# A change to a kernel

A Trainium2 kernel in Tile for eight cores. Each change is traced through the code before it is run; then its result is given, and at the end why.

## The inputs

From the reference program:

~~~python
kernel_name = 'mk_perceiver_d1_seqx_r8_58e566'
~~~

The reference program's inputs, by name, type and shape, before any split over the cores:

~~~text
x: bfloat16 [32, 64, 256]
ctx_2048: bfloat16 [32, 1601, 256]
L0_xattn_wq: bfloat16 [256, 256]
L0_xattn_bq: bfloat16 [256]
L0_xattn_wkv: bfloat16 [512, 256]
L0_xattn_bkv: bfloat16 [512]
L0_xattn_wp: bfloat16 [256, 256]
L0_xattn_bp: bfloat16 [256]
L0_attn_x_proj_w: bfloat16 [160, 256]
L0_attn_dt_proj_w: bfloat16 [256, 128]
L0_attn_dt_proj_b: bfloat16 [256]
L0_attn_A_log: bfloat16 [256, 16]
L0_attn_D_param: bfloat16 [256]
L0_ffn_gate_w: bfloat16 [64, 256]
L0_ffn_w_gate: bfloat16 [64, 96, 256]
L0_ffn_w_up: bfloat16 [64, 96, 256]
L0_ffn_w_down: bfloat16 [64, 256, 96]
~~~

## The kernel

This version passes the check below. Lines that stand in the diff are not repeated here, as marked.

~~~python
import numpy as np
import ml_dtypes
import concourse.bass as bass
import concourse.tile as tile
from concourse import mybir
BF = mybir.dt.bfloat16
F32 = mybir.dt.float32
AF = mybir.ActivationFunctionType
OP = mybir.AluOpType
AX = mybir.AxisListType
PSUM = bass.MemoryType.PSUM
MAGIC = 12582912.0
KEYS = 1601
KT = 13
def input_shard_spec():
    return {
        "x": (("core_a", "core_b", "hbm"), None, None),
        "ctx_2048": (("core_a", "core_b", "hbm"), None, None),
    }
def _consts():
    p = np.arange(128)
    ident = np.eye(128)
    mask4 = ((p[:, None] // 16) % 4 == np.arange(4)[None, :])
    red = (p[:, None] % 8 == np.arange(8)[None, :])
    tri = (p[:, None] < p[None, :])
    c = np.concatenate([ident, mask4, red, tri], axis=1).astype(np.float32)
    return c.astype(ml_dtypes.bfloat16)
def kernel(tc, ins, outs):
    nc = tc.nc
# ... lines 30 to 82 stand in the diff
        nc.sync.dma_start_transpose(dtpT[:], P["attn_dt_proj_w"][:, :])
        gwT = cp.tile([128, 2, 64], BF, name="gwT")
        nc.sync.dma_start_transpose(gwT[:], P["ffn_gate_w"][:, :])
        wgT = cp.tile([128, 2, 6144], BF, name="wgT")
        wuT = cp.tile([128, 2, 6144], BF, name="wuT")
        wdT = cp.tile([128, 2, 48, 128], BF, name="wdT")
        wg_f = P["ffn_w_gate"].rearrange("e f d -> (e f) d")
# ... lines 90 to 96 stand in the diff
            if s == 2:
                nc.sync.dma_start_transpose(wdT[:, 0], wdN[:].rearrange("d e f -> d (e f)"))
                wdN = load_wd(1)
# ... lines 100 to 124 stand in the diff
                    q[:].rearrange("p (h a d) -> p h a d", h=2, d=16), y[:].rearrange("p (a h d) -> p h a d", h=2, d=16),
# ... lines 126 to 197 stand in the diff
            nc.gpsimd.memset(vt[i][:, :, :, 16:17], 1.0)
        def kproj(b, c0, t):
            n = min(512, KEYS - c0)
            ps = misc([128, 512])
            for k in range(2):
                nc.tensor.matmul(
                    ps[:, :n], wkvT[:, k, t * 128 : (t + 1) * 128], cT[b][:, k, c0 : c0 + n], start=(k == 0), stop=(k == 1)
                )
            nc.vector.tensor_copy(kts[b % 2][:, t, c0 : c0 + n], ps[:, :n])
        def vproj(b, k0):
            v_ = vt[b % 2]
            ps = misc([128, 2, 256])
            nk = min(2, KT - k0)
            for i in range(nk):
                kn = min(128, KEYS - (k0 + i) * 128)
                for k in range(2):
                    nc.tensor.matmul(
                        ps[:kn, i, :], cT[b][:, k, (k0 + i) * 128 : (k0 + i) * 128 + kn], wkvT[:, k, 256:512], start=(k == 0), stop=(k == 1)
                    )
            if nk == 2:
                nc.vector.tensor_copy(v_[:, k0 : k0 + 2, :, 0:16], ps[:].rearrange("p i (h d) -> p i h d", d=16))
            else:
                nc.vector.tensor_copy(v_[:kn, k0, :, 0:16], ps[:kn, 0, :].rearrange("p (h d) -> p h d", d=16))
        def kv_units(b):
            u = []
            for c in range(4):
                u += [(kproj, b, c * 512, 0), (kproj, b, c * 512, 1), (vproj, b, 4 * c)]
# ... lines 225 to 232 stand in the diff
                for r in range(2):
                    nc.tensor.matmul(
                        s[:kn, r, t, :],
                        kt_[64 * r : 64 * r + 64, t, k * 128 : k * 128 + kn],
# ... lines 237 to 250 stand in the diff
        x2 = [cp.tile([128, 256], F32, name=f"x2_{p}") for p in range(2)]
        o_tok = [cp.tile([128, 2, 8, 16], F32, name=f"o_tok{p}") for p in range(2)]
        def normalize(b, o_ps):
            j = b % 2
            rec = wp_.tile([128, 8], F32, name="rec", tag="rec")
            for h2 in range(2):
                r = slice(64 * h2, 64 * h2 + 64)
                nc.vector.reciprocal(rec[r], o_ps[r, :, 16 + 17 * h2])
                nc.vector.tensor_tensor(
# ... lines 260 to 348 stand in the diff
            transpose2(x3, x3T[:])
            lg = misc([128, 64])
            for k in range(2):
                nc.tensor.matmul(lg[:], x3T[:, k, :], gwT[:, k, :], start=(k == 0), stop=(k == 1))
            ls = wp_.tile([128, 64], F32, name="ls", tag="ls")
            nc.vector.tensor_copy(ls[:], lg[:])
            m8 = wp_.tile([128, 8], F32, name="m8", tag="m8")
            nc.vector.max(m8[:], ls[:])
            rep = wp_.tile([128, 64], F32, name="rep", tag="rep")
            nc.vector.match_replace(rep[:], m8[:], ls[:], -3.0e38)
            mk = wp_.tile([128, 64], F32, name="mk", tag="mk")
            nc.vector.tensor_tensor(mk[:], rep[:], ls[:], OP.not_equal)
            nm = wp_.tile([128, 1], F32, name="nm", tag="nm")
            nc.vector.tensor_scalar(nm[:], m8[:, 0:1], -1.0, None, OP.mult)
            ex = wp_.tile([128, 64], F32, name="ex", tag="ex")
            es_ = wp_.tile([128, 1], F32, name="es", tag="es")
            nc.scalar.activation(ex[:], ls[:], AF.Exp, bias=nm[:], accum_out=es_[:])
            rs = wp_.tile([128, 1], F32, name="rs", tag="rs")
            nc.vector.reciprocal(rs[:], es_[:])
            w = wp_.tile([128, 64], BF, name="w", tag="w")
            nc.vector.scalar_tensor_tensor(w[:], ex[:], rs[:], mk[:], OP.mult, OP.mult)
            wps = misc([64, 128], BF)
            nc.tensor.transpose(wps[:], w[:], ident)
            wT = wp_.tile([64, 128], BF, name="wT", tag="wT")
            nc.vector.tensor_copy(wT[:], wps[:])
            return x3T, wT
        def moe(p, x3T, wT):
            acc = ap_.tile([128, 512], F32, name="acc", tag="acc")
            for c in range(12):
                gu = sp.tile([128, 2, 4, 128], F32, name="gu", tag="s")
                for i in range(4):
                    f0 = (c * 4 + i) * 128
                    for m, wt in enumerate((wgT, wuT)):
                        for k in range(2):
                            nc.tensor.matmul(gu[:, m, i, :], wt[:, k, f0 : f0 + 128], x3T[:, k, :], start=(k == 0), stop=(k == 1))
                wr = misc([128, 4, 128])
                for i in range(4):
                    f0 = (c * 4 + i) * 128
                    nc.tensor.matmul(wr[:, i, :], sel_e[:].rearrange("p e f -> p (e f)")[:, f0 : f0 + 128], wT[:], start=True, stop=True)
                sg = lp.tile([128, 4, 128], BF, name="sg", tag="sg", bufs=3)
                nc.scalar.activation(sg[:], gu[:, 0], AF.Silu)
                h1 = lp.tile([128, 4, 128], BF, name="h1", tag="h1", bufs=3)
                nc.vector.tensor_tensor(h1[:], gu[:, 1], sg[:], OP.mult)
                h2 = lp.tile([128, 4, 128], BF, name="h2", tag="h2", bufs=3)
                nc.vector.tensor_tensor(h2[:], wr[:], h1[:], OP.mult)
                for i in range(4):
# ... lines 395 to 421 stand in the diff
            inc = cc.remote_dma_broadcast_einops(every[:], fin[:].rearrange("p t d -> p (t d)"), remote_sem=recv, repeat="R p f -> S p R f")
            cc.wait_inc(recv, inc, acquire=[every[:]])
        of = out.rearrange("(r t b) l d -> r t (b l) d", r=8, t=2)
        for t in range(2):
            nc.sync.dma_start(of[:, t].rearrange("r p d -> p r d"), every[:, :, t * 256 : (t + 1) * 256])
~~~

## The check

Each version is built for the chip and then run in the instruction-level simulator with its race detector on. The run must end, and the outputs must be finite and agree with the reference within bounds. A version can fail by a data race, a semaphore race, a deadlock, NaN or inf, wrong values, a read of memory that it has not written, or a refusal by the build. The simulator fills memory that was never written with NaN and refuses most reads of bytes that still belong to an earlier tile. Tile gives a tile its slot at its first write; tiles of one tag take their slots in the order in which the code first writes them, while other ready work may be reordered; a deadlock over slots is found when the kernel is built. The race detector takes semaphore waits and drains, with what follows from them, as order. Queue order serves between TensorE's matmuls and transposes, except in the row-tile case below; on another engine it does not order a compute instruction's write after an earlier compute instruction's read, whatever the distance. It also counts as data races, when nothing orders them, two engines on one PSUM bank and 32-partition quadrant, reads included; two matmuls from different row tiles of one tiling mode into one bank and quadrant; and two Pool instructions in which different Q7 cores both read or both write the same 16 partitions, the cores being counted from each operand's start partition. A wait on an engine's compute instruction covers its earlier compute instructions. Most reads of SBUF or PSUM bytes last written under another tensor's name are refused, padding included.

## Change 1, to the kernel above

~~~diff
--- before.py
+++ after.py
@@ -30,53 +30,57 @@
     P = {k.replace("L0_", ""): v for k, v in ins.items()}
     out = outs[0]
     from contextlib import ExitStack
+    from itertools import chain, zip_longest
+    def zip_gens(*gens):
+        for _ in zip_longest(*gens):
+            yield
     es = ExitStack()
     with es:
         ec = es.enter_context
         cp = ec(tc.tile_pool(name="const", bufs=1))
         wp_ = ec(tc.tile_pool(name="work", bufs=2))
-        att_cm = tc.tile_pool(name="att", bufs=1)
-        atp = att_cm.__enter__()
+        atp = ec(tc.tile_pool(name="att", bufs=1))
+        lp = ec(tc.tile_pool(name="late", bufs=2))
         sp = ec(tc.tile_pool(name="spsum", bufs=2, space=PSUM))
-        mp = ec(tc.tile_pool(name="mpsum", bufs=3, space=PSUM))
-        ap_ = ec(tc.tile_pool(name="apsum", bufs=1, space=PSUM))
+        mp = ec(tc.tile_pool(name="mpsum", bufs=2, space=PSUM))
+        ap_ = ec(tc.tile_pool(name="apsum", bufs=2, space=PSUM))
         def misc(shape, dt=F32):
             return mp.tile(shape, dt, name="misc", tag="misc")
         x_t = cp.tile([128, 2, 256], BF, name="x_t")
         for p in range(2):
             nc.sync.dma_start(x_t[:, p, :], P["x"][2 * p : 2 * p + 2].rearrange("b l d -> (b l) d"))
         wq_n = cp.tile([128, 2, 256], BF, name="wq_n")
-        nc.scalar.dma_start(wq_n[:], P["xattn_wq"].rearrange("(t p) d -> p t d", p=128))
+        nc.sync.dma_start(wq_n[:], P["xattn_wq"].rearrange("(t p) d -> p t d", p=128))
         cst_d = nc.inline_tensor(_consts(), name="cst_tab")
         cst = cp.tile([128, 268], BF, name="cst")
-        nc.scalar.dma_start(cst[:], cst_d[:, :])
+        nc.sync.dma_start(cst[:], cst_d[:, :])
         ident = cst[:, 0:128]
         red = cst[:, 132:140]
         tri = cst[:, 140:268]
         mask4 = cp.tile([128, 4], F32, name="mask4")
         nc.vector.tensor_copy(mask4[:], cst[:, 128:132])
         lastk = cp.tile([4, 256], BF, name="lastk")
-        nc.scalar.dma_start(lastk[:], P["ctx_2048"][:, 1600, :])
+        nc.sync.dma_start(lastk[:], P["ctx_2048"][:, 1600, :])
         wkvT = cp.tile([128, 2, 512], BF, name="wkvT")
         nc.sync.dma_start_transpose(wkvT[:], P["xattn_wkv"][:, :])
         cT = [atp.tile([128, 2, 1616], BF, name=f"cT{b}") for b in range(4)]
         for b in range(4):
             nc.sync.dma_start_transpose(cT[b][:, :, 0:1600], P["ctx_2048"][b, 0:1600, :])
         wp_n = cp.tile([128, 2, 256], BF, name="wp_n")
-        nc.scalar.dma_start(wp_n[:], P["xattn_wp"].rearrange("(t p) d -> p t d", p=128))
+        nc.gpsimd.dma_start(wp_n[:], P["xattn_wp"].rearrange("(t p) d -> p t d", p=128))
         col = cp.tile([128, 4, 2], BF, name="col")
         with nc.allow_non_contiguous_dma("small vectors"):
-            nc.scalar.dma_start(col[:, 0, :], P["xattn_bq"].rearrange("(t p) -> p t", p=128))
-            nc.scalar.dma_start(col[:, 1, :], P["attn_dt_proj_b"].rearrange("(t p) -> p t", p=128))
-            nc.scalar.dma_start(col[:, 2, :], P["attn_D_param"].rearrange("(t p) -> p t", p=128))
+            nc.gpsimd.dma_start(col[:, 0, :], P["xattn_bq"].rearrange("(t p) -> p t", p=128))
+            nc.gpsimd.dma_start(col[:, 1, :], P["attn_dt_proj_b"].rearrange("(t p) -> p t", p=128))
+            nc.gpsimd.dma_start(col[:, 2, :], P["attn_D_param"].rearrange("(t p) -> p t", p=128))
         colf = cp.tile([128, 4, 2], F32, name="colf")
         nc.vector.tensor_copy(colf[:, 0:3, :], col[:, 0:3, :])
         bv_b = cp.tile([128, 256], BF, name="bv_b")
-        nc.scalar.dma_start(bv_b[:], P["xattn_bkv"][256:512].partition_broadcast(128))
+        nc.gpsimd.dma_start(bv_b[:], P["xattn_bkv"][256:512].partition_broadcast(128))
         bp_b = cp.tile([128, 256], BF, name="bp_b")
-        nc.scalar.dma_start(bp_b[:], P["xattn_bp"][0:256].partition_broadcast(128))
+        nc.gpsimd.dma_start(bp_b[:], P["xattn_bp"][0:256].partition_broadcast(128))
         alog = cp.tile([128, 2, 16], BF, name="alog")
-        nc.scalar.dma_start(alog[:], P["attn_A_log"].rearrange("(t p) n -> p t n", p=128))
+        nc.gpsimd.dma_start(alog[:], P["attn_A_log"].rearrange("(t p) n -> p t n", p=128))
         xpT = cp.tile([128, 2, 160], BF, name="xpT")
         nc.sync.dma_start_transpose(xpT[:], P["attn_x_proj_w"][:, :])
         dtpT = cp.tile([128, 1, 256], BF, name="dtpT")
@@ -90,7 +94,7 @@
         wu_f = P["ffn_w_up"].rearrange("e f d -> (e f) d")
         def load_wd(t):
             wdN = cp.tile([128, 64, 96], BF, name="wdN", tag="wdN")
-            nc.scalar.dma_start(wdN[:], P["ffn_w_down"][:, t * 128 : (t + 1) * 128, :].rearrange("e d f -> d e f"))
+            nc.gpsimd.dma_start(wdN[:], P["ffn_w_down"][:, t * 128 : (t + 1) * 128, :].rearrange("e d f -> d e f"))
             return wdN
         wdN = load_wd(0)
         for s in range(4):
@@ -100,25 +104,25 @@
             nc.sync.dma_start_transpose(wgT[:, :, s * 1536 : (s + 1) * 1536], wg_f[s * 1536 : (s + 1) * 1536, :])
             nc.sync.dma_start_transpose(wuT[:, :, s * 1536 : (s + 1) * 1536], wu_f[s * 1536 : (s + 1) * 1536, :])
         nc.sync.dma_start_transpose(wdT[:, 1], wdN[:].rearrange("d e f -> d (e f)"))
-        def layernorm(src, rows, name):
+        def layernorm(src, name, r=slice(0, 128)):
             st = wp_.tile([128, 6], F32, name=f"st_{name}", tag="st")
             mv = wp_.tile([128, 2], F32, name=f"mv_{name}", tag="mv")
-            nc.vector.bn_stats(st[:], src)
-            nc.vector.bn_aggr(mv[:], st[:])
+            nc.vector.bn_stats(st[r], src)
+            nc.vector.bn_aggr(mv[r], st[r])
             ve = wp_.tile([128, 1], F32, name=f"ve_{name}", tag="ve")
-            nc.gpsimd.tensor_scalar(ve[:], mv[:, 1:2], 1e-5, None, OP.add)
-            nc.gpsimd.tensor_tensor(mv[:, 1:2], ve[:], mhalf[:], OP.pow)
+            nc.vector.tensor_scalar(ve[r], mv[r, 1:2], 1e-5, None, OP.add)
+            nc.gpsimd.tensor_tensor(mv[r, 1:2], ve[r], mhalf[r], OP.pow)
             return mv
-        def quant(src, name, dq, perm=False):
+        def quant(src, name, dq, perm=False, r=slice(0, 128)):
             am = wp_.tile([128, 1], F32, name=f"am_{name}", tag="am")
-            nc.vector.tensor_reduce(am[:], src, AX.X, OP.max, apply_absolute_value=True)
+            nc.vector.tensor_reduce(am[r], src, AX.X, OP.max, apply_absolute_value=True)
             s = wp_.tile([128, 1], F32, name=f"s_{name}", tag="qs")
-            nc.vector.tensor_scalar(s[:], am[:], 1.0 / 127.0, 1e-8, OP.mult, OP.max)
+            nc.vector.tensor_scalar(s[r], am[r], 1.0 / 127.0, 1e-8, OP.mult, OP.max)
             inv = wp_.tile([128, 1], F32, name=f"inv_{name}", tag="qinv")
-            nc.vector.reciprocal(inv[:], s[:])
+            nc.vector.reciprocal(inv[r], s[r])
             y = wp_.tile([128, 256], F32, name=f"y_{name}", tag="qy")
-            nc.vector.tensor_scalar(y[:], src, inv[:], 127.0, OP.mult, OP.min)
-            nc.vector.tensor_scalar(y[:], y[:], -127.0, MAGIC, OP.max, OP.add)
+            nc.vector.tensor_scalar(y[r], src, inv[r], MAGIC, OP.mult, OP.add)
+            nc.vector.tensor_scalar(y[r], y[r], MAGIC + 127.0, MAGIC - 127.0, OP.min, OP.max)
             q = wp_.tile([128, 256], BF, name=f"q_{name}", tag="qq")
             if perm:
                 nc.vector.tensor_scalar(
@@ -126,72 +130,87 @@
                     MAGIC, s[:], OP.subtract, OP.mult,
                 )
             elif dq:
-                nc.vector.tensor_scalar(q[:], y[:], MAGIC, s[:], OP.subtract, OP.mult)
+                nc.vector.tensor_scalar(q[r], y[r], MAGIC, s[r], OP.subtract, OP.mult)
             else:
-                nc.vector.tensor_scalar(q[:], y[:], MAGIC, None, OP.subtract)
+                nc.vector.tensor_scalar(q[r], y[r], MAGIC, None, OP.subtract)
             return q, s
-        def transpose2(src, dst):
-            ps = misc([128, 2, 128], BF)
-            for t in range(2):
-                nc.tensor.transpose(ps[:, t, :], src[:, t * 128 : (t + 1) * 128], ident)
+        def transpose2(src, dst, r=slice(0, 128)):
+            n = r.stop - r.start
+            ps = misc([128, 2, n], BF)
+            for t in range(2):
+                nc.tensor.transpose(ps[:, t, :], src[r, t * 128 : (t + 1) * 128], ident[r, r])
             nc.vector.tensor_copy(dst, ps[:])
         mhalf = cp.tile([128, 1], F32, name="mhalf")
         nc.gpsimd.memset(mhalf[:], -0.5)
         xdT = cp.tile([128, 2, 256], BF, name="xdT")
         wqT = cp.tile([128, 2, 256], BF, name="wqT")
-        for p in range(2):
-            mv = layernorm(x_t[:, p, :], 128, f"x{p}")
+        wpT = cp.tile([128, 2, 256], BF, name="wpT")
+        qbd = atp.tile([128, 2, 4, 4, 64], BF, name="qbd")
+        xbp = cp.tile([128, 2, 256], F32, name="xbp")
+        def x_side(p):
+            mv = layernorm(x_t[:, p, :], f"x{p}")
             xn = wp_.tile([128, 256], F32, name="xn", tag="xn")
             nc.vector.tensor_scalar(xn[:], x_t[:, p, :], mv[:, 0:1], mv[:, 1:2], OP.subtract, OP.mult)
+            yield
             q, _ = quant(xn[:], f"x{p}", True)
+            yield
             transpose2(q, xdT[:, :, p * 128 : (p + 1) * 128])
-            q, _ = quant(wq_n[:, p, :], f"wq{p}", True)
-            transpose2(q, wqT[:, :, p * 128 : (p + 1) * 128])
-        lastT = misc([128, 2, 4], BF)
-        for t in range(2):
-            nc.tensor.transpose(lastT[:, t, :], lastk[:, t * 128 : (t + 1) * 128], ident[0:4, 0:4])
-        for b in range(4):
-            nc.vector.tensor_copy(cT[b][:, :, 1600:1601], lastT[:, :, b : b + 1])
-        qbd = atp.tile([128, 2, 4, 4, 64], BF, name="qbd")
-        for t in range(2):
-            ps = misc([128, 256])
+            yield
+        def w_side(src, dst, name, perm):
+            for p in range(2):
+                q, _ = quant(src[:, p, :], f"{name}{p}", True, perm=perm)
+                yield
+                transpose2(q, dst[:, :, p * 128 : (p + 1) * 128])
+                yield
+        def q_side(p):
+            for t in range(2):
+                ps = misc([128, 128])
+                for k in range(2):
+                    nc.tensor.matmul(
+                        ps[:], wqT[:, k, t * 128 : (t + 1) * 128], xdT[:, k, p * 128 : (p + 1) * 128], start=(k == 0), stop=(k == 1)
+                    )
+                qs = wp_.tile([128, 128], BF, name="qs", tag="qs_")
+                nc.vector.tensor_scalar(qs[:], ps[:], colf[:, 0, t : t + 1], None, OP.add)
+                for h in range(4):
+                    nc.vector.tensor_scalar(
+                        qbd[:, t, 2 * p : 2 * p + 2, h, :], qs[:].rearrange("p (b q) -> p b q", b=2), mask4[:, h : h + 1], None, OP.mult
+                    )
+                yield
+        def last_keys():
+            lastT = misc([128, 2, 4], BF)
+            for t in range(2):
+                nc.tensor.transpose(lastT[:, t, :], lastk[:, t * 128 : (t + 1) * 128], ident[0:4, 0:4])
+            for b in range(4):
+                nc.vector.tensor_copy(cT[b][:, :, 1600:1601], lastT[:, :, b : b + 1])
+        def run(*gens):
+            for g in gens:
+                for _ in g:
+                    pass
+        asel = cp.tile([128, 2, 16, 16, 8], BF, name="asel")
+        diagD = cp.tile([128, 2, 128], BF, name="diagD")
+        rsel = cp.tile([128, 16, 16, 8], BF, name="rsel")
+        xbc = cp.tile([128, 2, 2, 16, 8], BF, name="xbc")
+        def scan_consts():
+            for p in range(2):
+                nc.gpsimd.tensor_tensor(xbp[:, p, :], x_t[:, p, :], bp_b[:], OP.add)
+            aneg = cp.tile([128, 2, 16], F32, name="aneg")
+            nc.scalar.activation(aneg[:], alog[:], AF.Exp)
+            anb = cp.tile([128, 2, 16], BF, name="anb")
+            nc.gpsimd.tensor_scalar(anb[:], aneg[:], -1.0, None, OP.mult)
+            for t in range(2):
+                nc.gpsimd.tensor_tensor(
+                    asel[:, t],
+                    ident.rearrange("p (g j) -> p g j", j=8).unsqueeze(2).to_broadcast([128, 16, 16, 8]),
+                    anb[:, t, :].unsqueeze(1).unsqueeze(3).to_broadcast([128, 16, 16, 8]),
+                    OP.mult,
+                )
+            nc.gpsimd.tensor_copy(rsel[:], ident.rearrange("p (g j) -> p g j", j=8).unsqueeze(2).to_broadcast([128, 16, 16, 8]))
             for k in range(2):
-                nc.tensor.matmul(ps[:], wqT[:, k, t * 128 : (t + 1) * 128], xdT[:, k, :], start=(k == 0), stop=(k == 1))
-            qs = wp_.tile([128, 256], BF, name="qs", tag="qs_")
-            nc.vector.tensor_scalar(qs[:], ps[:], colf[:, 0, t : t + 1], None, OP.add)
-            for h in range(4):
-                nc.vector.tensor_scalar(
-                    qbd[:, t, :, h, :], qs[:].rearrange("p (b q) -> p b q", b=4), mask4[:, h : h + 1], None, OP.mult
-                )
-        wpT = cp.tile([128, 2, 256], BF, name="wpT")
-        for p in range(2):
-            q, _ = quant(wp_n[:, p, :], f"wp{p}", True, perm=True)
-            transpose2(q, wpT[:, :, p * 128 : (p + 1) * 128])
-        xbp = cp.tile([128, 2, 256], F32, name="xbp")
-        for p in range(2):
-            nc.gpsimd.tensor_tensor(xbp[:, p, :], x_t[:, p, :], bp_b[:], OP.add)
-        aneg = cp.tile([128, 2, 16], F32, name="aneg")
-        nc.scalar.activation(aneg[:], alog[:], AF.Exp)
-        anb = cp.tile([128, 2, 16], BF, name="anb")
-        nc.vector.tensor_scalar(anb[:], aneg[:], -1.0, None, OP.mult)
-        asel = cp.tile([128, 2, 16, 16, 8], BF, name="asel")
-        for t in range(2):
-            nc.gpsimd.tensor_tensor(
-                asel[:, t],
-                ident.rearrange("p (g j) -> p g j", j=8).unsqueeze(2).to_broadcast([128, 16, 16, 8]),
-                anb[:, t, :].unsqueeze(1).unsqueeze(3).to_broadcast([128, 16, 16, 8]),
-                OP.mult,
-            )
-        rsel = cp.tile([128, 16, 16, 8], BF, name="rsel")
-        nc.gpsimd.tensor_copy(rsel[:], ident.rearrange("p (g j) -> p g j", j=8).unsqueeze(2).to_broadcast([128, 16, 16, 8]))
-        xbc = cp.tile([128, 2, 2, 16, 8], BF, name="xbc")
-        for k in range(2):
-            nc.gpsimd.tensor_copy(
-                xbc[:, k], xpT[:, k, 128:160].rearrange("p (i n) -> p i n", i=2).unsqueeze(3).to_broadcast([128, 2, 16, 8])
-            )
-        diagD = cp.tile([128, 2, 128], BF, name="diagD")
-        for t in range(2):
-            nc.gpsimd.tensor_scalar(diagD[:, t, :], ident, colf[:, 2, t : t + 1], None, OP.mult)
+                nc.gpsimd.tensor_copy(
+                    xbc[:, k], xpT[:, k, 128:160].rearrange("p (i n) -> p i n", i=2).unsqueeze(3).to_broadcast([128, 2, 16, 8])
+                )
+            for t in range(2):
+                nc.gpsimd.tensor_scalar(diagD[:, t, :], ident, colf[:, 2, t : t + 1], None, OP.mult)
         vt = [atp.tile([128, KT, 16, 17], BF, name=f"vt{i}") for i in range(2)]
         kts = [atp.tile([128, 2, KEYS], BF, name=f"kts{i}") for i in range(2)]
         for i in range(2):
@@ -225,8 +244,9 @@
                 if c < 3:
                     u.append((vproj, b, 4 * c + 2))
             return u
-        def attend_step(b, k, o_ps):
-            kt_, v_ = kts[b % 2], vt[b % 2]
+        def scores(i):
+            b, k = divmod(i, KT)
+            kt_ = kts[b % 2]
             kn = min(128, KEYS - k * 128)
             s = sp.tile([128, 2, 2, 256], F32, name="s", tag="s")
             for t in range(2):
@@ -237,14 +257,21 @@
                         qbd[64 * r : 64 * r + 64, t, b].rearrange("p h q -> p (h q)"),
                         start=True, stop=True, tile_position=(64 * r, 0),
                     )
+            return s
+        def weights(i, s):
+            kn = min(128, KEYS - (i % KT) * 128)
             e = atp.tile([128, 2, 2, 256], BF, name="e", tag="e", bufs=3)
             nc.scalar.activation(e[:kn], s[:kn], AF.Exp, scale=0.25)
+            return e
+        def values(i, e, o_ps):
+            b, k = divmod(i, KT)
+            kn = min(128, KEYS - k * 128)
             for hp in range(8):
                 t, r, h2 = hp // 4, (hp % 4) // 2, hp % 2
                 nc.tensor.matmul(
                     o_ps[:, hp, :],
                     e[:kn, r, t, h2 * 128 : h2 * 128 + 128],
-                    v_[:kn, k, 2 * hp : 2 * hp + 2, :].rearrange("p h d -> p (h d)"),
+                    vt[b % 2][:kn, k, 2 * hp : 2 * hp + 2, :].rearrange("p h d -> p (h d)"),
                     start=(k == 0 and hp == 0), stop=(k == KT - 1), skip_group_check=True,
                 )
         x1 = [cp.tile([128, 256], F32, name=f"x1_{p}") for p in range(2)]
@@ -260,89 +287,102 @@
                     o_tok[b // 2][64 * j : 64 * j + 64, h2], o_ps[r, :, 17 * h2 : 17 * h2 + 16],
                     rec[r].unsqueeze(2).to_broadcast([64, 8, 16]), OP.mult,
                 )
-        def post_attn(p):
+        def post_attn(p, r):
             o = o_tok[p]
-            nc.vector.tensor_tensor(o[:], o[:], bv_b[:].rearrange("p (a h d) -> p h a d", h=2, d=16), OP.add)
-            q, s = quant(o[:].rearrange("p a h d -> p (a h d)"), f"o{p}", False)
+            n = r.stop - r.start
+            nc.vector.tensor_tensor(o[r], o[r], bv_b[r].rearrange("p (a h d) -> p h a d", h=2, d=16), OP.add)
+            q, s = quant(o[r].rearrange("p a h d -> p (a h d)"), f"o{p}_{r.start}", False, r=r)
+            yield
             oT = wp_.tile([128, 2, 128], BF, name="oT", tag="oT")
-            transpose2(q, oT[:])
+            transpose2(q, oT[:, :, r], r)
+            yield
             ps = misc([128, 256])
             for k in range(2):
-                nc.tensor.matmul(ps[:], oT[:, k, :], wpT[:, k, :], start=(k == 0), stop=(k == 1))
-            nc.vector.scalar_tensor_tensor(x1[p][:], ps[:], s[:], xbp[:, p, :], OP.mult, OP.add)
-        def mamba(p):
-            mv = layernorm(x1[p][:], 128, f"m{p}")
+                nc.tensor.matmul(ps[r], oT[:, k, r], wpT[:, k, :], start=(k == 0), stop=(k == 1))
+            nc.vector.scalar_tensor_tensor(x1[p][r], ps[r], s[r], xbp[r, p, :], OP.mult, OP.add)
+            yield
+        def mamba(p, r, hc_eng):
+            n = r.stop - r.start
+            nb = n // 64
+            ng = 512 // n
+            nm = f"{p}_{r.start}"
+            mv = layernorm(x1[p][r], f"m{nm}", r)
             xm = wp_.tile([128, 256], BF, name="xm", tag="xm")
-            nc.vector.tensor_scalar(xm[:], x1[p][:], mv[:, 0:1], mv[:, 1:2], OP.subtract, OP.mult)
-            xmT = wp_.tile([128, 2, 128], BF, name="xmT", tag="xmT")
-            transpose2(xm, xmT[:])
-            dl = misc([128, 128])
+            nc.vector.tensor_scalar(xm[r], x1[p][r], mv[r, 0:1], mv[r, 1:2], OP.subtract, OP.mult)
+            yield
+            xmT = wp_.tile([128, 2, n], BF, name="xmT", tag="xmT")
+            transpose2(xm, xmT[:], r)
+            yield
+            dl = misc([128, 3, n])
             for k in range(2):
-                nc.tensor.matmul(dl[:], xpT[:, k, 0:128], xmT[:, k, :], start=(k == 0), stop=(k == 1))
-            dls = wp_.tile([128, 128], BF, name="dls", tag="dls")
-            nc.vector.tensor_copy(dls[:], dl[:])
-            bc = misc([128, 2, 128])
+                nc.tensor.matmul(dl[:, 0, :], xpT[:, k, 0:128], xmT[:, k, :], start=(k == 0), stop=(k == 1))
             for i in range(2):
                 for k in range(2):
-                    nc.tensor.matmul(
-                        bc[:, i, :],
-                        xbc[:, k, i].rearrange("p n j -> p (n j)"),
-                        xmT[:, k, :], start=(k == 0), stop=(k == 1),
-                    )
-            bcs = wp_.tile([128, 2, 128], BF, name="bcs", tag="bcs")
-            nc.vector.tensor_copy(bcs[:], bc[:])
-            dtp = misc([128, 2, 128])
-            for t in range(2):
-                nc.tensor.matmul(dtp[:, t, :], dtpT[:, 0, t * 128 : (t + 1) * 128], dls[:], start=True, stop=True)
-            z = wp_.tile([128, 2, 128], F32, name="z", tag="z")
+                    nc.tensor.matmul(dl[:, 1 + i, :], xbc[:, k, i].rearrange("p n j -> p (n j)"), xmT[:, k, :], start=(k == 0), stop=(k == 1))
+            bcs = wp_.tile([128, 3, n], BF, name="bcs", tag="bcs")
+            nc.vector.tensor_copy(bcs[:], dl[:])
+            yield
+            dtp = misc([128, 2, n])
+            for t in range(2):
+                nc.tensor.matmul(dtp[:, t, :], dtpT[:, 0, t * 128 : (t + 1) * 128], bcs[:, 0, :], start=True, stop=True)
+            z = wp_.tile([128, 2, n], F32, name="z", tag="z")
             for t in range(2):
                 nc.vector.tensor_scalar(z[:, t, :], dtp[:, t, :], colf[:, 1, t : t + 1], None, OP.add)
-            za = wp_.tile([128, 2, 128], F32, name="za", tag="za")
-            nc.vector.tensor_scalar(za[:], z[:], -1.0, None, OP.mult)
-            nc.vector.tensor_tensor(za[:], za[:], z[:], OP.min)
+            za = wp_.tile([128, 2, n], F32, name="za", tag="za")
+            nc.vector.scalar_tensor_tensor(za[:], z[:], -1.0, z[:], OP.mult, OP.min)
+            yield
             nc.scalar.activation(za[:], za[:], AF.Exp)
             nc.scalar.activation(za[:], za[:], AF.Ln, bias=1.0)
-            dt_ = wp_.tile([128, 2, 128], BF, name="dt", tag="dt")
+            dt_ = wp_.tile([128, 2, n], BF, name="dt", tag="dt")
             nc.vector.scalar_tensor_tensor(dt_[:], z[:], 0.0, za[:], OP.max, OP.add)
-            dtx = wp_.tile([128, 2, 128], BF, name="dtx", tag="dtx")
+            dtx = wp_.tile([128, 2, n], BF, name="dtx", tag="dtx")
             nc.vector.tensor_tensor(dtx[:], dt_[:], xmT[:], OP.mult)
+            yield
             y_ps = ap_.tile([128, 512], F32, name="y_ps", tag="acc")
             for t in range(2):
-                nc.tensor.matmul(y_ps[:, t * 128 : (t + 1) * 128], xmT[:, t, :], diagD[:, t, :], start=(t == 0), stop=False, skip_group_check=True)
-            for t in range(2):
-                for hb in range(2):
-                    da = sp.tile([128, 8, 128], F32, name="da", tag="s")
-                    for g in range(8):
-                        nc.tensor.matmul(
-                            da[:, g, :], asel[:, t, hb * 8 + g].rearrange("p n j -> p (n j)"), dt_[:, t, :], start=True, stop=True
-                        )
-                    ab = lp.tile([128, 8, 128], F32, name="ab", tag="ab")
-                    nc.scalar.activation(ab[:], da[:], AF.Exp)
+                nc.tensor.matmul(y_ps[r, t * 128 : (t + 1) * 128], xmT[:, t, :], diagD[:, t, :], start=(t == 0), stop=False, skip_group_check=True)
+            pend = None
+            for t in range(2):
+                for c in range(16 // (2 * ng)):
+                    ab = lp.tile([128, 2 * ng, n], F32, name="ab", tag="ab")
+                    bx = lp.tile([128, 2 * ng, n], BF, name="bx", tag="bx")
+                    for i in range(2):
+                        g0 = (c * 2 + i) * ng
+                        sl = slice(i * ng, (i + 1) * ng)
+                        da = misc([128, ng, n])
+                        for g in range(ng):
+                            nc.tensor.matmul(da[:, g, :], asel[:, t, g0 + g].rearrange("p n j -> p (n j)"), dt_[:, t, :], start=True, stop=True)
+                        nc.scalar.activation(ab[:, sl, :], da[:], AF.Exp)
+                        dx = misc([128, ng, n])
+                        for g in range(ng):
+                            nc.tensor.matmul(dx[:, g, :], rsel[:, g0 + g].rearrange("p n j -> p (n j)"), dtx[:, t, :], start=True, stop=True)
+                        nc.vector.tensor_tensor(bx[:, sl, :], dx[:], bcs[:, 1, :].unsqueeze(1).to_broadcast([128, ng, n]), OP.mult)
+                        yield
                     nc.gpsimd.memset(ab[:].rearrange("p g (b l) -> p g b l", l=64)[:, :, :, 0:1], 0.0)
-                    bx = lp.tile([128, 8, 128], BF, name="bx", tag="bx")
-                    for i in range(2):
-                        dx = misc([128, 4, 128])
-                        for g in range(4):
-                            c0 = (hb * 8 + i * 4 + g) * 8
-                            nc.tensor.matmul(
-                                dx[:, g, :], rsel[:, c0 // 8].rearrange("p n j -> p (n j)"), dtx[:, t, :], start=True, stop=True
-                            )
-                        nc.vector.tensor_tensor(
-                            bx[:, i * 4 : i * 4 + 4, :], dx[:], bcs[:, 0, :].unsqueeze(1).to_broadcast([128, 4, 128]), OP.mult
-                        )
-                    hs = lp.tile([128, 8, 128], BF, name="hs", tag="hs")
+                    hs = lp.tile([128, 2 * ng, n], BF, name="hs", tag="hs")
                     nc.vector.tensor_tensor_scan(
                         hs[:].rearrange("p g l -> p (g l)"), ab[:].rearrange("p g l -> p (g l)"), bx[:].rearrange("p g l -> p (g l)"), 0.0, OP.mult, OP.add
                     )
-                    hc = lp.tile([128, 8, 128], BF, name="hc", tag="hc")
-                    nc.vector.tensor_tensor(hc[:], hs[:], bcs[:, 1, :].unsqueeze(1).to_broadcast([128, 8, 128]), OP.mult)
-                    for g in range(8):
-                        c0 = t * 128 + (hb * 8 + g) * 8
-                        nc.tensor.matmul(y_ps[:, c0 : c0 + 8], hc[:, g, :], red, start=False, stop=(t == 1 and hb == 1 and g == 7), skip_group_check=True)
-            nc.vector.tensor_tensor(x2[p][:], x1[p][:], y_ps[:, 0:256], OP.add)
+                    hc = lp.tile([128, 2 * ng, n], BF, name="hc", tag="hc")
+                    hc_eng.tensor_tensor(hc[:], hs[:], bcs[:, 2, :].unsqueeze(1).to_broadcast([128, 2 * ng, n]), OP.mult)
+                    if pend is not None:
+                        pend()
+                    def emit_y(t=t, c=c, hc=hc):
+                        for g in range(2 * ng):
+                            c0 = t * 128 + (c * 2 * ng + g) * 8
+                            nc.tensor.matmul(y_ps[r, c0 : c0 + 8], hc[:, g, :], red, start=False, stop=(c0 == 248), skip_group_check=True)
+                    pend = emit_y
+                    yield
+            yield
+            yield
+            pend()
+            nc.vector.tensor_tensor(x2[p][r], x1[p][r], y_ps[r, 0:256], OP.add)
+            yield
+        sel_e = lp.tile([64, 64, 96], BF, name="sel_e", bufs=1)
+        nc.gpsimd.tensor_copy(sel_e[:], ident[0:64, 0:64].unsqueeze(2).to_broadcast([64, 64, 96]))
         fin = cp.tile([128, 2, 256], BF, name="fin")
         def router(p):
-            mv = layernorm(x2[p][:], 128, f"f{p}")
+            mv = layernorm(x2[p][:], f"f{p}")
             x3 = wp_.tile([128, 256], BF, name="x3", tag="x3")
             nc.vector.tensor_scalar(x3[:], x2[p][:], mv[:, 0:1], mv[:, 1:2], OP.subtract, OP.mult)
             x3T = wp_.tile([128, 2, 128], BF, name="x3T", tag="x3T")
@@ -395,27 +435,60 @@
                     f = c * 4 + i
                     nc.tensor.matmul(acc[:, 0:256], h2[:, i, :], wdT[:, :, f, :], start=(f == 0), stop=(f == 47))
             nc.vector.tensor_tensor(fin[:, p, :], acc[:, 0:256], x2[p][:], OP.add)
-        for u in kv_units(0):
-            u[0](*u[1:])
-        for b in range(4):
-            o_ps = ap_.tile([128, 8, 34], F32, name="o_ps", tag="acc")
-            nxt = kv_units(b + 1) if b < 3 else []
-            for k in range(KT):
-                attend_step(b, k, o_ps)
-                for u in nxt[len(nxt) * k // KT : len(nxt) * (k + 1) // KT]:
+        full, lo, hi = slice(0, 128), slice(0, 64), slice(64, 128)
+        last_keys()
+        kv0 = kv_units(0)
+        early = zip_gens(x_side(0), w_side(wq_n, wqT, "wq", False))
+        for n, _ in enumerate(early):
+            if n < 3:
+                kv0[n][0](*kv0[n][1:])
+        run(q_side(0))
+        side = chain(x_side(1), q_side(1), w_side(wp_n, wpT, "wp", True))
+        scan_consts()
+        def adv(n=1):
+            for _ in range(n):
+                if next(side, None) is None:
+                    pass
+        total = 4 * KT
+        sc = {}
+        with tc.manual_schedule(engines={mybir.EngineType.PE, mybir.EngineType.Activation}):
+            sc[0] = scores(0)
+            o_ps = None
+            pending = list(kv0[3:])
+            for i in range(total):
+                b, k = divmod(i, KT)
+                if k == 0:
+                    o_ps = ap_.tile([128, 8, 34], F32, name="o_ps", tag="acc")
+                    nxt = kv_units(b + 1) if b < 3 else []
+                if i + 1 < total:
+                    sc[i + 1] = scores(i + 1)
+                e = weights(i, sc.pop(i))
+                todo = nxt[len(nxt) * k // KT : len(nxt) * (k + 1) // KT]
+                if i == 0:
+                    pend_units = []
+                if pending:
+                    pend_units += todo
+                    todo, pending = pending[:2], pending[2:]
+                elif pend_units:
+                    todo = todo + pend_units[:1]
+                    pend_units = pend_units[1:]
+                for u in todo:
                     u[0](*u[1:])
-            normalize(b, o_ps)
-            if b % 2:
-                post_attn(b // 2)
-        att_cm.__exit__(None, None, None)
-        lp = ec(tc.tile_pool(name="late", bufs=2, reuse_waits="tile"))
-        sel_e = lp.tile([64, 64, 96], BF, name="sel_e", bufs=1)
-        nc.gpsimd.tensor_copy(sel_e[:], ident[0:64, 0:64].unsqueeze(2).to_broadcast([64, 64, 96]))
-        for p in range(2):
-            mamba(p)
-        rt = [router(p) for p in range(2)]
-        for p in range(2):
-            moe(p, *rt[p])
+                adv(1)
+                values(i, e, o_ps)
+                if k == KT - 1 and b < 3:
+                    normalize(b, o_ps)
+                    if b == 1:
+                        side = chain(side, post_attn(0, full), mamba(0, full, nc.gpsimd))
+                    if b == 2:
+                        side = chain(side, post_attn(1, lo), mamba(1, lo, nc.vector))
+        normalize(3, o_ps)
+        run(side)
+        run(post_attn(1, hi), mamba(1, hi, nc.vector))
+        rt0 = router(0)
+        moe(0, *rt0)
+        rt1 = router(1)
+        moe(1, *rt1)
         every = lp.tile([128, 8, 512], BF, name="every", bufs=1)
         with tc.collective(replica_groups=[list(range(8))], shared_outs=[every[:]], sems=1) as cc:
             (recv,) = cc.sems
~~~

### Trace

1. The hunks, in the diff's order:
   - Head: `zip_gens` is added. `att` becomes a pool held to the end of the kernel. `late` is opened at the top (`bufs=2`). `mpsum` goes from 3 to 2 buffers and `apsum` from 1 to 2. Several loads move from the scalar queue to sync or gpsimd.
   - `load_wd`: the `wdN` load moves to gpsimd.
   - `layernorm`, `quant`, `transpose2`: a partition slice `r` is added, and the rounding clamp is rewritten on `y`.
   - Setup becomes generators `x_side`, `w_side`, `q_side`, `last_keys`, `scan_consts`; `qs` is now [128,128].
   - `attend_step` is split into `scores`, `weights`, `values`.
   - `post_attn` and `mamba` become generators over `r`. `dl` holds three groups, `da` moves from tag `s` to `misc`, and `y_ps` still shares `acc` with `o_ps`.
   - `sel_e` is allocated earlier.
   - The driver is one loop of 52 steps under `manual_schedule`. The lines `att_cm.__exit__(None, None, None)` and `lp = ec(tc.tile_pool(name="late", bufs=2, reuse_waits="tile"))` are gone.

2. PSUM space. `s` and `gu` are 1024 fp32 per partition, 4 KiB, two banks; two buffers make 4 banks. `misc` tiles reach 2 KiB: `[128, ng, n]` is 4·128 or 8·64 = 512 fp32, one bank; two buffers make 2. `acc` is 512 fp32, one bank, two buffers make 2. That is 8 banks of 8, and the old 4 + 3 + 1 was also 8. It fits exactly. `dl` is 3·128 = 384 fp32, 1536 bytes, inside its bank.

3. The quant clamp. Formerly the scaled value was clamped to ±127 and then MAGIC was added. Now MAGIC is added first and the clamp is to MAGIC ± 127. The bounds 12583039 and 12582785 are whole numbers below 2^24, exact in fp32. The quotient is at most about 127 because `s` is at least `am`/127. The same integers result.

4. `qbd` writers. Does `scores(26)`, the first step of b = 2, read `qbd` before `q_side(1)` writes it? `side` begins with `x_side(1)` (3 yields), `q_side(1)` (2), `w_side` (4). With `adv(1)` per step, `q_side(1)` is done near i = 4, while `scores(26)` is issued at i = 25. For b = 0 and 1, `run(q_side(0))` fills `2 * p : 2 * p + 2` with p = 0 before `scores(0)`. The writes precede the reads.

5. `kv0`. The early loop issues units 0, 1 and 2: `kproj` for chunk 0 twice, then `vproj` at 0. The remaining 8 go two per step through `pending`. `scores(0..3)` need chunk 0 and `scores(4)`, issued at i = 3, needs chunk 1, whose units are `kv0[4]` and `kv0[5]`. `kv0[3:5]` go at i = 0 and `kv0[5:7]` at i = 1. `values(2)` needs `vproj` at 2, which is `kv0[3]`. This order closes.

6. `acc` rotation. The first writes run o0, o1, o2, y0, o3, then y1 of the `lo` half, y1 of the `hi` half and the two `acc` tiles of `moe`, across two slots. `normalize(1)` is issued at i = 25, and `mamba(0)` starts `y_ps` after the two earlier stages of `side`, well into b = 2. `o_ps` of b = 3 needs a slot freed by `normalize(2)`, issued before it. Then y1 needs y0's or o3's slot: `chain` makes `mamba(0)` end before `post_attn(1, lo)` starts. No cycle shows in the printed order.

7. SBUF space. The old code closed `att` before `late` opened, so their bytes could overlap. Now both are open together, so the sum per partition has to be formed.
   - `const`, small loads: `x_t` 1024, `wq_n` 1024, `cst` 536, `mask4` 16, `lastk` 512, `wkvT` 2048, `wp_n` 1024, `col` 16, `colf` 32, `bv_b` 512, `bp_b` 512, `alog` 64, `xpT` 640, `dtpT` 512, `gwT` 256: 8728.
   - `const`, FFN: `wgT`, `wuT`, `wdT` at 24576 each, and `wdN` 64·96·2 = 12288: 86016.
   - `const`, rest: `mhalf` 4, `xdT`/`wqT`/`wpT` 3072, `xbp` 2048, `asel` 8192, `diagD` 512, `rsel` 4096, `xbc` 1024, `aneg` and `anb` 192, `x1`, `x2`, `o_tok` 6144, `fin` 1024: 26308. `const` totals 121052.
   - `work`, two buffers per tag, large tags only: `xn` 2048, `qy` 2048, `qq` 1024, `qs_` 512, `oT` 1024, `xm` 1024, `xmT` 1024, `bcs` 1536, `z` 2048, `za` 2048, `dt` 1024, `dtx` 1024, `x3` 1024, `x3T` 1024, `ls`/`rep`/`mk`/`ex` 2048, `w` 256, `wT` 512: 21248.
   - `att`: `cT` 4·6464 = 25856, `qbd` 4096, `vt` 14144, `kts` 12808, `e` 3·2048 = 6144: 63048.
   - `late`: `ab` 2·4096, `bx`, `hs`, `hc` 3·4096, `sel_e` 12288, `every` 8192, `sg`, `h1`, `h2` 9216: 50176.

8. Checking the sum against the passing code. There, `const` + `att` + `work` (about 21760 with the old `dls` and wider `qs`) is about 205860 bytes. The Trainium skill's SBUF page gives 224 KiB active per partition on trn2, about 208 KiB (212992 bytes) once the 16 KiB descriptor scratch is taken. The old sum fits with about 7 KB left, so the arithmetic agrees with the constant. The smaller `late` reused the place of `att`.

9. The new total is 121052 + 21248 + 63048 + 50176 = 255524 bytes. That is about 42500 over 212992, and about 26000 over even the full 229376. Could slots be shared to save it? No tile here is given an `offset=`, so sharing follows the tag inside one pool, and these are separate tags in pools that stay open to the end of the `ExitStack`. No tile in `late` shrank: `ab` is 8·128 or 16·64 fp32, 4096 bytes either way. The excess stands.

10. Remaining places. `post_attn(1, hi)` uses `ident[r, r]` and outputs `ps[r]` at partitions 64..127; row and column starts of 64 are legal. The `hc` product on gpsimd reads SBUF only, and so does the `anb` scaling. The old bound `s[:]` in the `perm` branch pairs with full `r`. Nothing here comes before allocation.

11. Weighing: the orders over `qbd`, `kv0` and `acc` close, and PSUM fills exactly 8 banks. The SBUF excess is met on every schedule, while the kernel is being built and before any instruction runs. The forecast is that the build refuses the kernel for lack of SBUF space.

Verdict before the run: the build refuses it (chance of passing: 7 in 100).

### Result

The version was refused by the build.

~~~text
ValueError: Not enough space for pool "late" with 49 kb per partition, max_allocated=0 in MemoryType.SB. There was 6.5 kb per partition left
Pool allocated at kernel.py:52
~~~

## Trying a fix

Steps 7 to 9 found this fault. The message's 49 kb is pool "late" (50176 bytes in step 7); its 6.5 kb is what `const`, `work` and `att` leave, near step 8's 7 KB. The repair must remove tiles whose lives never meet from this simultaneous sum.

~~~diff
--- before.py
+++ after.py
@@ -40,6 +40,8 @@
         cp = ec(tc.tile_pool(name="const", bufs=1))
         wp_ = ec(tc.tile_pool(name="work", bufs=2))
-        atp = ec(tc.tile_pool(name="att", bufs=1))
-        lp = ec(tc.tile_pool(name="late", bufs=2))
+        ea = ExitStack()
+        atp = ea.enter_context(tc.tile_pool(name="att", bufs=1))
+        ew = ExitStack()
+        wdp = ew.enter_context(tc.tile_pool(name="wdn", bufs=1))
         sp = ec(tc.tile_pool(name="spsum", bufs=2, space=PSUM))
         mp = ec(tc.tile_pool(name="mpsum", bufs=2, space=PSUM))
@@ -94,5 +96,5 @@
         wu_f = P["ffn_w_up"].rearrange("e f d -> (e f) d")
         def load_wd(t):
-            wdN = cp.tile([128, 64, 96], BF, name="wdN", tag="wdN")
+            wdN = wdp.tile([128, 64, 96], BF, name="wdN", tag="wdN")
             nc.gpsimd.dma_start(wdN[:], P["ffn_w_down"][:, t * 128 : (t + 1) * 128, :].rearrange("e d f -> d e f"))
             return wdN
@@ -105,4 +107,6 @@
             nc.sync.dma_start_transpose(wuT[:, :, s * 1536 : (s + 1) * 1536], wu_f[s * 1536 : (s + 1) * 1536, :])
         nc.sync.dma_start_transpose(wdT[:, 1], wdN[:].rearrange("d e f -> d (e f)"))
+        ew.close()
+        lp = ea.enter_context(tc.tile_pool(name="scan", bufs=2, reuse_waits="tile"))
         def layernorm(src, name, r=slice(0, 128)):
             st = wp_.tile([128, 6], F32, name=f"st_{name}", tag="st")
@@ -360,5 +364,5 @@
                         yield
                     nc.gpsimd.memset(ab[:].rearrange("p g (b l) -> p g b l", l=64)[:, :, :, 0:1], 0.0)
-                    hs = lp.tile([128, 2 * ng, n], BF, name="hs", tag="hs")
+                    hs = lp.tile([128, 2 * ng, n], BF, name="hs", tag="hs", bufs=1)
                     nc.vector.tensor_tensor_scan(
                         hs[:].rearrange("p g l -> p (g l)"), ab[:].rearrange("p g l -> p (g l)"), bx[:].rearrange("p g l -> p (g l)"), 0.0, OP.mult, OP.add
@@ -379,6 +383,4 @@
             nc.vector.tensor_tensor(x2[p][r], x1[p][r], y_ps[r, 0:256], OP.add)
             yield
-        sel_e = lp.tile([64, 64, 96], BF, name="sel_e", bufs=1)
-        nc.gpsimd.tensor_copy(sel_e[:], ident[0:64, 0:64].unsqueeze(2).to_broadcast([64, 64, 96]))
         fin = cp.tile([128, 2, 256], BF, name="fin")
         def router(p):
@@ -486,4 +488,8 @@
         run(side)
         run(post_attn(1, hi), mamba(1, hi, nc.vector))
+        ea.close()
+        lp = ec(tc.tile_pool(name="late", bufs=2, reuse_waits="tile"))
+        sel_e = lp.tile([64, 64, 96], BF, name="sel_e", bufs=1)
+        nc.gpsimd.tensor_copy(sel_e[:], ident[0:64, 0:64].unsqueeze(2).to_broadcast([64, 64, 96]))
         rt0 = router(0)
         moe(0, *rt0)
~~~

Moving `wdN` out of `const` leaves about 18.5 kb above `att`. The scan tiles need 8192 + 4096 + 2048 + 4096 = 18432 bytes, 18 kb, with one `hs`; `hc` keeps two because `pend` reads the older one. `late` then needs 29696 bytes in place of `att`. The margin is about half a kilobyte. Waits over reused bytes point backwards in the code. A fault in the interleaved schedule or the half-tile Pool work may still show. Chance of passing: 57 in 100.

The patched version passed the check.

The run confirms that the patched pool layout fits and that the interleaved schedule and half-tile Pool work pass the check; the patched version was not run on a chip. The patch cures the fault for the check. It gives up the second `hs` buffer and the change's early building of `sel_e`. Sharing the dead `cT` slots with `ab` may be another place to save, but no run here tries it. No hunk was tested alone.

## Why change 1 failed

Pools that are open together must fit together; that rule comes from the message, and the usable partition size comes from the Trainium skill's SBUF page. Before the change, `att_cm.__exit__(None, None, None)` closed `att` before `late` opened, so the two could use the same bytes, and `reuse_waits="tile"` stood on the later pool.

On a chip. The build refuses this version, so no program exists and nothing reaches a chip.

The trace in hindsight. Steps 7 to 9 decided it, and their sum holds.

Step 5 is false where it says "The remaining 8 go two per step": `kv_units(0)` gives 12 units plus 3 for `c < 3`, 15 in all, so 12 remain. Its indices for chunk 1 are right and its order still closes. Step 1 is false where it counts `last_keys` and `scan_consts` among the generators: neither contains a `yield`, and each runs as a plain function when it is called.

The build stopped the failing version before the orders of steps 4 to 6 could show. The patched version keeps the driver's order over `qbd`, `kv0` and `acc`, and it passed.

To carry over. When a change makes pools open together that were not before, by an earlier opening or a later close, add up in bytes all pools then open together, against the usable partition size, even if no tile grew.
